# A change to a kernel

A Trainium2 kernel in raw Bass. Each change is traced through the code before it is run; then its result is given, and at the end why.

## The inputs

From the reference program:

~~~python
kernel_name = 'mk_pixart_seq_d4_seqx_r8_2205f4'
~~~

The reference program's inputs, by name, type and shape:

~~~text
x: float32 [32, 128, 128]
cond_1024: float32 [32, 128]
ctx_1024: float32 [32, 77, 128]
mask_BxS2_bf1: bool [32, 77]
mask_SxS_bk0: bool [128, 128]
L0_xcond_adaLN_W: float32 [128, 1152]
L0_xcond_adaLN_b: float32 [1152]
L0_xcond_norm1_w: float32 [128]
L0_xcond_qkv_W: float32 [128, 384]
L0_xcond_attn_out_W: float32 [128, 128]
L0_xcond_normc_w: float32 [128]
L0_xcond_cq_W: float32 [128, 128]
L0_xcond_ck_W: float32 [128, 128]
L0_xcond_cv_W: float32 [128, 128]
L0_xcond_co_W: float32 [128, 128]
L0_xcond_norm2_w: float32 [128]
L0_xcond_mlp_W1: float32 [128, 512]
L0_xcond_mlp_b1: float32 [512]
L0_xcond_mlp_W2: float32 [512, 128]
L0_xcond_mlp_b2: float32 [128]
L1_xcond_ln_gamma: float32 [128]
L1_xcond_ln_beta: float32 [128]
L1_xcond_Wq: float32 [128, 128]
L1_xcond_Wk: float32 [128, 128]
L1_xcond_Wv: float32 [128, 128]
L1_xcond_router_W: float32 [384, 3]
L1_xcond_router_b: float32 [3]
L1_xcond_e_w1: float32 [3, 384, 256]
L1_xcond_e_b1: float32 [3, 256]
L1_xcond_e_w2: float32 [3, 256, 128]
L1_xcond_e_b2: float32 [3, 128]
L1_xcond_gate_w1: float32 [384, 128]
L1_xcond_gate_b1: float32 [128]
L1_xcond_gate_w2: float32 [128, 128]
L1_xcond_gate_b2: float32 [128]
L1_xcond_out_w: float32 [128, 128]
L1_xcond_out_b: float32 [128]
L2_xcond_Wq: float32 [128, 128]
L2_xcond_bq: float32 [128]
L2_xcond_Wkv: float32 [128, 256]
L2_xcond_bkv: float32 [256]
L2_xcond_Wp: float32 [128, 128]
L2_xcond_bp: float32 [128]
L2_xcond_Wss_q: float32 [128, 256]
L2_xcond_bss_q: float32 [256]
L2_xcond_Wss_kv: float32 [128, 256]
L2_xcond_bss_kv: float32 [256]
L3_xcond_ln1_g: float32 [128]
L3_xcond_ln1_b: float32 [128]
L3_xcond_aff1_w: float32 [128, 256]
L3_xcond_aff1_b: float32 [256]
L3_xcond_ln2_g: float32 [128]
L3_xcond_ln2_b: float32 [128]
L3_xcond_aff2_w: float32 [128, 256]
L3_xcond_aff2_b: float32 [256]
L3_xcond_sa_qw: float32 [128, 128]
L3_xcond_sa_qb: float32 [128]
L3_xcond_sa_kw: float32 [128, 128]
L3_xcond_sa_kb: float32 [128]
L3_xcond_sa_vw: float32 [128, 128]
L3_xcond_sa_vb: float32 [128]
L3_xcond_sa_ow: float32 [128, 128]
L3_xcond_sa_ob: float32 [128]
L3_xcond_ca_qw: float32 [128, 128]
L3_xcond_ca_qb: float32 [128]
L3_xcond_ca_kw: float32 [128, 128]
L3_xcond_ca_kb: float32 [128]
L3_xcond_ca_vw: float32 [128, 128]
L3_xcond_ca_vb: float32 [128]
L3_xcond_ca_ow: float32 [128, 128]
L3_xcond_ca_ob: float32 [128]
L3_xcond_ffn_w1: float32 [128, 512]
L3_xcond_ffn_b1: float32 [512]
L3_xcond_ffn_w2: float32 [512, 128]
L3_xcond_ffn_b2: float32 [128]
~~~

## The kernel

This version passes the check below. Parts that the changes do not touch are left out, as marked.

~~~python
from contextlib import ExitStack
import numpy as np
import concourse.bass as bass
from concourse import mybir
F32 = mybir.dt.float32
F32R = mybir.dt.float32r
BF16 = mybir.dt.bfloat16
U8 = mybir.dt.uint8
U32 = mybir.dt.uint32
ALU = mybir.AluOpType
ACT = mybir.ActivationFunctionType
AX_X = mybir.AxisListType.X
B, S, D = 32, 128, 128
NH, HD = 16, 8
NG, NJ, TILE = 4, 4, 32
# ... lines 16 to 21 left out
QUAD = 4
# ... lines 23 to 51 left out
PHASES = [(0, 2 * NB), (2 * NB, NQ)]
# ... lines 53 to 55 left out
        self.engine, self.met = engine, {}
    def wait_ge(self, sem, value):
        if value > self.met.get(id(sem), 0):
            self.engine.wait_ge(sem, value)
            self.met[id(sem)] = value
class Layer:
    def __init__(self, name, first, nk, mask):
        self.name, self.first, self.nk, self.mask = name, first, nk, mask
        self.rope = name == "l0"
        self.gated = name in ("l0", "l0c")
        self.wq, self.wk, self.wv, self.wo = (f"{name}_{s}" for s in "qkvo")
LAYERS = [Layer("l0", 0, S, "qk"), Layer("l0c", NB, SK, "kv"),
          Layer("l2", 2 * NB, SK, None), Layer("l3s", 3 * NB, S, None), Layer("l3c", 4 * NB, SK, None)]
def layer_of(q):
    return LAYERS[q // NB]
# ... lines 71 to 76 left out
def norms():
    found = []
    for phase, (lo, hi) in enumerate(PHASES):
        for q in range(lo, hi):
# ... lines 81 to 96 left out
NORM_AT = [{it.slot: it for it in NORMS if (it.q >= 2 * NB) == bool(phase)} for phase in range(2)]
# ... lines 98 to 100 left out
def slots_of(it):
    n, (lo, hi) = it.index - A_NORMS, (4 * q for q in PHASES[it.q >= 2 * NB])
    if 0 <= n < 4:
        return [lo - 16 + n // 2] * QUAD, lo - 16 + n // 2, (lo - 14, lo - 14, lo - 12, lo - 10)[n]
    if n in (4, 5, 6):
        return [(lo - 9, lo - 8, lo - 8)[n - 4]] * QUAD, (lo - 7, lo - 7, lo - 3)[n - 4], (lo - 6, lo - 5, lo - 3)[n - 4]
    last = it.slot - (2 if it.family else 3)
    if last < lo + 3 or it.slot > hi:
# ... lines 109 to 139 left out
def build(nc, a, out_x):
    with ExitStack() as ctx:
# ... lines 142 to 217 left out
        scores = psum("scores", [128, NG, 512])
        row_scores = psum("row_scores", [128, 2, 512])
        quad_bank, av_bank = psum("quads", [128, 512]), psum("weighed", [128, 512])
        banks = [scores[:, j, :] for j in range(NG)] + [row_scores[:, j, :] for j in range(2)] + [quad_bank[:, :], av_bank[:, :]]
        weighed_cols, max_cols = slice(0, 2 * S), slice(2 * S, 3 * S)
        ld = {key: sem("ld_" + key) for key in ["mask_qk", "mask_kv", "ctx", "neg_row", "rows", "gate_rows"]
# ... lines 224 to 238 left out
        negmax_turned, max_rounded, max_split, nblk_done = (sem(s) for s in ("negmax_turned", "max_rounded", "max_split", "nblk_done"))
        scores_done, shifted, exp_done, av_done = sem("scores_done"), sem("shifted"), sem("exp_done"), sem("av_done")
        nat_done, rden_done, attn_done = sem("nat_done"), sem("rden_done"), sem("attn_done")
# ... lines 242 to 248 left out
        r_keys_mm, r_keys, r_scores, r_max, r_sub, r_exp, r_sum, r_rec, r_p = (
            sem("r_" + s) for s in ("keys_mm", "keys", "scores", "max", "sub", "exp", "sum", "rec", "p"))
# ... lines 251 to 262 left out
        def affine(it):
            seqs = slice(it.c * QUAD, (it.c + 1) * QUAD)
# ... lines 265 to 319 left out
        def first_layer_at(t, hi):
            c, rest = divmod(t - 4 * hi, 2)
            return c if rest == 0 and 0 <= c < NB else None
        def folding_at(t, hi):
            return t - 4 * hi - 5 if 0 <= t - 4 * hi - 5 < FOLDING else None
        def second_layer_at(t, hi):
            c, rest = divmod(t - 4 * hi - 3, 2)
            return c if rest == 0 and 0 <= c < NB else None
        def k_bank(q):
            return quad_bank[:, :] if q else scores[:, 1, :]
        def rope_by_pool(q, which):
            return layer_of(q).rope and (q, which) != (0, 1)
        def mod_bank(c):
            return row_scores[:, 1, :] if c < 2 else scores[:, 0, :]
        def pair_landed(m):
            return ld[f"pair{m % PAIRS}"], 16 * 2 * len(PARTS) * (m // PAIRS + 1)
        def keys_of(m, nk):
            return k_ring[m % PAIRS].rearrange("p j k -> p (j k)")[:, 0:NJ * 2 * nk].rearrange("p (j k) -> p j k", j=NJ)
        def q_ready(q):
            return (rope_done, 2 * q + 1) if layer_of(q).rope else (q_done, q - NB + 1)
# ... lines 340 to 347 left out
        def turned_bank(it):
            return quad_bank[:, :] if turned_in_quads(it) else scores[:, 1, :]
        def out_bank(q):
            return scores[:, 1, :] if q + 2 in (2 * NB, 2 * NB + 1, NQ, NQ + 1) else quad_bank[:, :]
        def q_by_act(q):
            return NB <= q < 2 * NB or q >= 2 * NB + 1
        def first_quad(n):
            return any(4 * lo <= n < 4 * lo + 4 for lo, _ in PHASES)
        def from_end(n):
            return min(4 * hi - n for _, hi in PHASES if n < 4 * hi)
        def score_banks(n, h):
            return row_scores[:, :, :] if h and n % 2 and from_end(n) <= 5 else scores[:, 2 * h:2 * h + 2, :]
        def row_banks(n, h):
            return scores[:, 2:4, :] if h == 0 and first_quad(n) else row_scores[:, :, :]
        def row_banks_read(n, h):
            return max_done, 2 * n + h - (1 if first_quad(n) else 0)
        def k_ready(q):
            return (rope_done, 2 * q + 2) if layer_of(q).rope else (k_done, q - NB + 1)
# ... lines 366 to 398 left out
        mlp_banks, mlp_out_bank = [scores[:, 2, :], scores[:, 3, :], row_scores[:, 0, :], row_scores[:, 1, :]], av_bank[:, :]
        mlp_t = [four(1, i) for i in range(2)]
        def tensor_program(e):
            w = Waits(e)
            def spread_live():
                w.wait_ge(ld["const"], 16)
                w.wait_ge(dve_setup, DVE_AT["live32"])
                e.matmul(av_bank[:, 0:S], W["ones"][0:TILE, :], live32, start=True, stop=True).then_inc(pe_setup, 1)
# ... lines 407 to 413 left out
            def gates_and_context():
                w.wait_ge(dve_setup, DVE_AT["live_diag"])
                for i in range(3):
                    at = (3 * i + 2) * D
                    e.matmul(av_bank[0:B, i * D:(i + 1) * D], condT, W["l0_ada"][:, at:at + D], start=True, stop=True)
                e.transpose(av_bank[0:SK, 3 * D:3 * D + B], neg_bk[:, :], ident[0:B, 0:B])
                e.matmul(av_bank[:, 3 * D + B:3 * D + 2 * B], W["ones"][0:B, :], live_diag[:, :], start=True,
                         stop=True).then_inc(pe_setup, 1)
            def keep_busy(times, bank):
                for _ in range(times):
                    e.matmul(bank, ident, W["ones"], start=True, stop=True)
            w.wait_ge(ld["const"], 16)
            keep_busy(4, scores[:, 2, 0:128])
            spread_live()
            keep_busy(3, scores[:, 2, 0:128])
# ... lines 429 to 446 left out
            def project_q(q, seqs=slice(0, QUAD)):
                layer = layer_of(q)
                at = slice(seqs.start * S, seqs.stop * S)
                w.wait_ge(L(layer.wq), 16)
                xn_ready(q)
                mm = e.matmul(quad_bank[:, at], W[layer.wq], xn[q % 3][:, at], start=True, stop=True)
                if seqs.stop == QUAD:
                    mm.then_inc(proj_q, 1)
            def project_k(q, seqs=slice(0, QUAD)):
                layer = layer_of(q)
                at = slice(seqs.start * layer.nk, seqs.stop * layer.nk)
                if layer.name == "l2":
                    w.wait_ge(ln_done, NORM_OF["l2k", q].index + 1)
                elif layer.name in ("l0c", "l3c"):
                    w.wait_ge(ld["ctx"], 16)
                mm = e.matmul(k_bank(q)[:, at], W[layer.wk], kv_source(q)[:, at], start=True, stop=True)
                if seqs.stop == QUAD:
                    mm.then_inc(proj_k, 1)
            def project_v(q):
                layer = layer_of(q)
                w.wait_ge(act_setup, ACT_AT["l0mod1"])
                for s in range(QUAD):
                    mm = e.matmul(scores[0:layer.nk, 0, s * D:(s + 1) * D],
                                  kv_source(q)[:, s * layer.nk:(s + 1) * layer.nk], W[layer.wv], start=True, stop=True)
                mm.then_inc(proj_v, 1)
            def project_out(q):
                w.wait_ge(attnT_done, QUAD * (q + 1))
                for s in range(QUAD):
                    mm = e.matmul(out_bank(q)[:, s * D:(s + 1) * D], attnT[q % 2][:, s * S:(s + 1) * S],
                                  W[layer_of(q).wo], start=True, stop=True)
                mm.then_inc(wo_done, 1)
            def mask_rows(n, h, opens):
                if layer_of(n // QUAD).mask == "qk":
                    w.wait_ge(dve_setup, DVE_AT["neg_qk"])
                    w.wait_ge(act_setup, ACT_AT["ident_bf"])
                    if opens:
                        w.wait_ge(*row_banks_read(n, h))
                    for i in range(2):
                        at = slice(TILE * (2 * h + i), TILE * (2 * h + i + 1))
                        for c in range(NG):
                            mm = e.matmul(row_banks(n, h)[TILE * c:TILE * (c + 1), i, :], ident_bf[at, at],
                                          neg_qk[at, c, :].unsqueeze(1).to_broadcast([TILE, NJ, S]), start=opens,
                                          stop=not opens, skip_group_check=True, tile_position=(TILE * (2 * h + i), TILE * c))
                    if not opens:
                        mm.then_inc(rows_done, 1)
            def rows(n, h):
                q, s = divmod(n, QUAD)
                layer, cols = layer_of(q), NJ * layer_of(q).nk
                masked_after = layer.mask == "qk" and h == 0
                w.wait_ge(kblk_r_done, n + 1)
                w.wait_ge(qr_done, q + 1)
                w.wait_ge(*row_banks_read(n, h))
                if layer.mask == "kv":
                    w.wait_ge(ld["neg_row"], 64)
                    w.wait_ge(act_setup, ACT_AT["ones_bf"])
                    b = n % B
                    for i in range(2):
                        g = 2 * h + i
                        e.matmul(row_banks(n, h)[:, i, 0:cols], ones_bf[TILE * g:TILE * g + 1, :],
                                 neg_row[TILE * g:TILE * g + 1, b:b + 1, :].to_broadcast([1, NJ, SK]),
                                 start=True, stop=False, skip_group_check=True, tile_position=(TILE * g, 0))
                for i in range(2):
                    at = slice(TILE * (2 * h + i), TILE * (2 * h + i + 1))
                    mm = e.matmul(row_banks(n, h)[:, i, 0:cols], qr[q % 3][at, s * S:(s + 1) * S], kblk_r[n % 2][at, 0:cols],
                                  start=layer.mask is None or masked_after, stop=not masked_after, skip_group_check=True,
                                  tile_position=(TILE * (2 * h + i), 0))
                mm.then_inc(rows_in if masked_after else rows_done, 1)
# ... lines 514 to 519 stand in the diff
                w.wait_ge(exp_done, 2 * n - 1)
                w.wait_ge(act_setup, ACT_AT["neg_kq"])
                for c in range(NG):
                    for g in (2 * h, 2 * h + 1):
                        at = slice(TILE * g, TILE * (g + 1))
                        mm = e.matmul(scores[TILE * c:TILE * (c + 1), g, :], ident_bf[at, at],
                                      neg_kq[at, c, :].unsqueeze(1).to_broadcast([TILE, NJ, S]), start=not h, stop=bool(h),
                                      skip_group_check=True, tile_position=(TILE * g, TILE * c))
                if h:
                    mm.then_inc(shifted, 1)
            def exact(n):
                q, s = divmod(n, QUAD)
                layer, nk = layer_of(q), layer_of(q).nk
                if from_end(n) <= 5:
                    w.wait_ge(exp_done, 2 * n - 1)
                    w.wait_ge(max_done, 2 * (n + from_end(n)))
                else:
                    w.wait_ge(exp_done, 2 * n)
                m, half = divmod(n, 2)
                w.wait_ge(*pair_landed(m))
                for j in range(NJ):
                    for g in range(NG):
                        at = slice(TILE * g, TILE * (g + 1))
                        mm = e.matmul(score_banks(n, g // 2)[0:nk, g % 2, j * S:(j + 1) * S],
                                      keys_of(m, nk)[at, j, half * nk:(half + 1) * nk].bitcast(F32R),
                                      q_ring[m % PAIRS][at, j, half * S:(half + 1) * S].bitcast(F32R),
                                      start=j == 0 and (layer.mask != "qk" or g >= 2), stop=False, skip_group_check=True,
                                      tile_position=(TILE * g, 0))
                mm.then_inc(scores_done, 1)
            def shift(n, h):
                q, s = divmod(n, QUAD)
                nk = layer_of(q).nk
                masked_after = h and layer_of(q).mask == "qk"
                w.wait_ge(nblk_done, q + 1)
                w.wait_ge(act_setup, ACT_AT["select"])
                for i in range(2):
                    at = slice(TILE * (2 * h + i), TILE * (2 * h + i + 1))
                    mm = e.matmul(score_banks(n, h)[0:nk, i, :], select[at, s, 0:nk], nblk[q % 2][at, :], start=False, stop=not masked_after,
                                  skip_group_check=True, tile_position=(TILE * (2 * h + i), 0))
                if not masked_after:
                    mm.then_inc(shifted, 1)
            def weigh(n):
                q, s = divmod(n, QUAD)
                nk = layer_of(q).nk
                w.wait_ge(exp_done, 2 * n + 2)
                w.wait_ge(v_done, q + 1)
                w.wait_ge(nat_done, n)
                for g in range(NG):
                    i2, i1 = divmod(g, 2)
                    for j in range(NJ):
                        at = q % 2 * VCOLS + (s * NH + g * NJ + j) * TILE + (0 if i1 else 16)
                        mm = e.matmul(av_bank[TILE * j:TILE * j + TILE, i2 * S:(i2 + 1) * S], v[0:nk, at:at + TILE],
                                      p[n % 2][0:nk, g * NJ + j, :], start=i1 == 0, stop=i1 == 1, skip_group_check=True,
                                      tile_position=(0, TILE * j))
                mm.then_inc(av_done, 1)
            def first_layer(phase, c, hi, chunks=range(4)):
                weight, in_done, act_done = (("l0_w1", mlp_in, mlp_act), ("l3_w1", ffn_in, ffn_act))[phase]
                w.wait_ge(L(weight), 16)
                w.wait_ge(max_done, 8 * hi)
                w.wait_ge(exp_done, 8 * hi - (2 if chunks.stop == 2 else 0))
                w.wait_ge(ln_done, NORM_OF[("l0m", "l3f")[phase], hi - NB + c].index + 1)
                for f in chunks:
                    w.wait_ge(act_done, 4 * (c - 1) + f + 1)
                    e.matmul(mlp_banks[f], W[weight][:, f * 128:(f + 1) * 128], quad(normT, c), start=True,
                             stop=True).then_inc(in_done, 1)
            def second_layer(phase, c, hi):
                weight, act_done, out_done, freed = (("l0_w2", mlp_act, mlp_out, mlp_read), ("l3_w2", ffn_act, ffn_out, ffn_x))[phase]
                w.wait_ge(nat_done, 4 * hi)
                w.wait_ge(freed, c)
                w.wait_ge(act_done, 4 * c + 4)
                for s in range(QUAD):
                    for k in range(4):
                        mm = e.matmul(mlp_out_bank[:, s * D:(s + 1) * D], mlp_h[c % 2][k][:, s * S:(s + 1) * S],
                                      W[weight][:, k * D:(k + 1) * D], start=(k == 0), stop=(k == 3))
                mm.then_inc(out_done, 1)
            def attention(phase, first=-16, last=None):
                lo, hi = PHASES[phase]
                end = 4 * hi + TAIL if last is None else 4 * lo + last
                jobs, quads, norm_at = range(4 * lo, 4 * hi), range(lo, hi), NORM_AT[phase]
                def scores_read(t):
                    qi, cl = divmod(t, QUAD)
                    if t in norm_at and not turned_in_quads(norm_at[t]):
                        w.wait_ge(*turned_read(norm_at[t]))
                    if cl == 2 and qi - 2 in quads and qi >= hi:
                        w.wait_ge(wo_read, qi - 1)
                    if cl == 2 and qi + 1 in quads:
                        w.wait_ge(v_done, qi + 2)
                def quads_read(t):
                    qi, cl = divmod(t, QUAD)
                    if cl == 0 and qi + 2 in quads and qi + 2 != 0:
                        if layer_of(qi + 2).rope:
                            w.wait_ge(rope_half, 4 * (qi + 2) + 4)
                        else:
                            w.wait_ge(k_done, qi + 2 - NB + 1)
                    if cl == 1 and qi + 3 in quads and layer_of(qi + 3).name == "l3c":
                        w.wait_ge(raw_done, (qi + 3) % NB + 1)
                    if t in norm_at and turned_in_quads(norm_at[t]):
                        w.wait_ge(*turned_read(norm_at[t]))
                    if cl == 2 and qi - 2 in quads and qi < hi:
                        w.wait_ge(wo_read, qi - 1)
                    if cl == 3 and qi + 3 in quads:
                        if layer_of(qi + 3).rope:
# ... lines 622 to 638 stand in the diff
                        w.wait_ge(exp_done, early)
                        project_v(qi + 1)
                    if t in norm_at and not turned_in_quads(norm_at[t]):
                        w.wait_ge(exp_done, early)
                        turn_normed(norm_at[t])
                    if t == -2 * QUAD:
                        project_k(0)
# ... lines 646 to 664 stand in the diff
                    if t + 5 in jobs:
                        mask_rows(t + 5, 1, True)
                    if t in (4 * lo, 4 * lo + 1):
                        w.wait_ge(max_done, 8 * lo + 8)
                    if masked:
                        scores_read(t - 1)
                        mask_scores(t, 0)
                    if t + 5 in jobs:
                        rows(t + 5, 1)
                    scores_read(t - 1)
# ... lines 675 to 710 stand in the diff
                        first_prototypes(t - 4 * hi)
                    if t == -11:
                        modulate(range(2, 9))
                    if t == -8:
                        gates_and_context()
                    if t == -7:
                        w.wait_ge(act_setup, ACT_AT["l0mod1"])
                        keep_busy(5, scores[:, 0, 0:128])
                    c = first_layer_at(t, hi)
                    if c is not None:
                        first_layer(phase, c, hi, range(0 if c else 2, 4))
                    if second_layer_at(t, hi) is not None:
                        second_layer(phase, second_layer_at(t, hi), hi)
                    if phase == 0 and folding_at(t, hi) is not None:
                        fold_weights(folding_at(t, hi))
            def first_prototypes(slot):
                if slot == 11:
                    w.wait_ge(exp_done, 16 * NB)
                    w.wait_ge(wo_read, 2 * NB)
                    w.wait_ge(fold_done, FOLDING)
                    project_keys(0)
                if slot == 12:
                    turn_nx(0)
                if slot == 13:
                    prototype_scores(0)
                if slot == 14:
                    turn_weights(0)
                if slot == 15:
                    w.wait_ge(ln_done, A_NORMS)
                    evidence(0)
                if slot == 17:
                    evidence_logits(0)
                    project_keys(1)
# ... lines 744 to 829 left out
            def routed():
# ... lines 831 to 900 left out
                keep_busy(4, scores[:, 1, 0:128])
# ... lines 902 to 937 left out
        def vector_program(e):
# ... lines 939 to 958 left out
            def setup_rope():
                w.wait_ge(pe_setup, PE_AT["live"])
                for table, src in ((cos_live, W["rope_cos"]), (sin_live, W["rope_sin"])):
                    e.tensor_tensor(table[:, 0, :], av_bank[:, 0:S], src, ALU.mult).then_inc(dve_setup, 1)
                e.tensor_scalar(dead_bc, av_bank[:, 0:S], -1.0, 1.0, ALU.mult, ALU.add).then_inc(dve_setup, 1)
# ... lines 964 to 993 left out
            def setup_gates():
                w.wait_ge(pe_setup, PE_AT["kv"])
                w.wait_ge(ld["gate_rows"], 16)
                e.tensor_tensor(gates, av_bank[0:B, 0:3 * D].rearrange("p (g d) -> p g d", g=3), gate_rows,
                                ALU.add).then_inc(dve_setup, 1)
                e.tensor_copy(neg_kb[:, :], av_bank[0:SK, 3 * D:3 * D + B]).then_inc(dve_setup, 1)
                e.tensor_copy(live_bc[:, :], av_bank[:, 3 * D + B:3 * D + 2 * B]).then_inc(dve_setup, 1)
# ... lines 1001 to 1038 left out
            def row_max(n, h):
                q, s = divmod(n, QUAD)
                nk = layer_of(q).nk
                w.wait_ge(rows_done, 2 * n + h + 1)
                w.wait_ge(max_split, q - 1)
                e.tensor_reduce(negmax[q % 2][:, 2 * h:2 * h + 2, s * NJ:(s + 1) * NJ],
                                row_banks(n, h)[:, :, 0:NJ * nk].rearrange("p g (j k) -> p g j k", j=NJ), AX_X, ALU.max,
                                negate=True).then_inc(max_done, 1)
            def spread_max(q):
                w.wait_ge(negmax_turned, q + 1)
                w.wait_ge(shifted, 8 * (q - 1))
                e.tensor_tensor(nblk[q % 2][:, :].rearrange("p (j s) -> p j s", j=NJ),
                                av_bank[:, max_cols].unsqueeze(1).to_broadcast([128, NJ, S]),
                                W["row_head"].unsqueeze(2).to_broadcast([128, NJ, S]), ALU.mult).then_inc(nblk_done, 1)
            def turn_blocks(n):
                w.wait_ge(av_done, n + 1)
                w.wait_ge(attn_done, n - 1)
                e.transpose(nat[n % 2][:, :, :].rearrange("p c (i s) -> p (c i) s", i=NG),
                            av_bank[:, weighed_cols].rearrange("p (i b s) -> p b i s", i=2, b=NG)).then_inc(nat_done, 1)
            def invert(n):
                w.wait_ge(nat_done, n + 1)
# ... lines 1060 to 1077 left out
            def gated_perceptron(c, hi):
                t = mlp_t[c % 2]
                w.wait_ge(mlp_out, c + 1)
                w.wait_ge(nat_done, 4 * hi)
                w.wait_ge(mlp_added, c - 1)
                w.wait_ge(ld["rows"], 16)
# ... lines 1084 to 1114 left out
            def take_folded(k):
                out = bank_x
                w.wait_ge(fold_mm, k + 1)
                if k == 0:
# ... lines 1119 to 1121 left out
                    w.wait_ge(ld["rows"], 16)
# ... lines 1123 to 1170 left out
            def attention(phase, first=-16, last=None):
                lo, hi = PHASES[phase]
                end = 4 * hi + TAIL if last is None else 4 * lo + last
                jobs, quads, norm_at = range(4 * lo, 4 * hi), range(lo, hi), NORM_AT[phase]
                def stats(t):
                    for k, (it, seqs) in enumerate(STATS_AT.get((phase == 1, t), ())):
                        seqs = seqs[1:] if k == 0 and gap_stats(t) else seqs
                        if seqs:
                            take_stats(it, seqs)
                def gap_stats(t):
                    return t in jobs and layer_of(t // QUAD).nk != S and t % QUAD < 2 and (phase == 1, t) in STATS_AT
                def deferred(t):
                    return t in jobs and t + 1 in jobs and layer_of(t // QUAD).nk != S
                def own_affine(t):
                    if t in norm_at and not norm_at[t].family and not affine_by_act(norm_at[t]):
                        scale_normed(norm_at[t])
                def own_residual(t):
                    qi, cl = divmod(t, QUAD)
                    if cl == 2 and qi - 2 in quads and not sum_by_pool(qi - 2):
                        residual(qi - 2)
                for t in range(4 * lo + first, end):
                    qi, cl = divmod(t, QUAD)
                    masked = t in jobs and layer_of(qi).mask == "qk"
                    wide = t in jobs and layer_of(qi).nk == S
                    if t + 5 in jobs:
                        row_max(t + 5, 1)
                    if deferred(t - 1):
                        own_affine(t - 1)
                        own_residual(t - 1)
                    if t - 2 in jobs:
                        invert(t - 2)
                    if t - 3 in jobs:
                        turn_back(t - 3)
# ... lines 1204 to 1209 stand in the diff
                        rotate(qi + 2, 1)
                    if cl == 3 and qi + 3 in quads and layer_of(qi + 3).rope:
                        rotate(qi + 3, 0)
                    if wide:
                        stats(t)
                    if not masked and cl == 3 and qi + 1 in quads:
                        spread_max(qi + 1)
                    if t in norm_at and norm_at[t].family and not affine_by_act(norm_at[t]):
# ... lines 1218 to 1227 stand in the diff
                        own_affine(t)
                    if not wide:
                        stats(t)
                    if not wide and not deferred(t):
                        own_residual(t)
                    if cl == 3 and qi + 3 in quads and not layer_of(qi + 3).rope and not q_by_act(qi + 3):
                        take_q(qi + 3)
                    if t == -13:
                        setup_rope()
                    if t == -12:
                        setup_modulation()
                        setup_context_mask()
                    if t == -10:
                        setup_row_mask()
                    if t == -7:
                        setup_gates()
                    if t == -4:
                        setup_column_mask()
                    if phase == 0 and last is None:
                        if t == 4 * hi + 13:
                            softmax_max(0)
                            softmax_divide(0)
                        if t == 4 * hi + 17:
                            routed_stats(2)
                            router_max(0)
                    c = second_layer_at(t, hi)
                    if c is not None and phase == 0:
                        gated_perceptron(c, hi)
                    elif c is not None:
                        perceptron(c)
                    if phase == 0 and t == 4 * hi + 4:
                        prepare_folding()
                    if phase == 0 and folding_at(t, hi) is not None:
# ... lines 1261 to 1387 left out
        def scalar_program(e):
# ... lines 1389 to 1431 left out
            def round_k(q):
                cols = QUAD * layer_of(q).nk
# ... lines 1434 to 1440 left out
            def scale_and_shift(it):
                scale, shift, ready, value = affine(it)
# ... lines 1443 to 1448 left out
                for s in range(QUAD):
                    at = slice(s * it.n, (s + 1) * it.n)
                    done = e.activation(norm_target(it)[:, at], turned_bank(it)[:, at], ACT.Identity, bias=shift[:, s:s + 1],
                                        scale=scale[:, s:s + 1])
                done.then_inc(ln_done, 1)
            def take_k(q):
                layer = layer_of(q)
                cols = QUAD * layer.nk
# ... lines 1457 to 1459 left out
                if layer.mask == "kv":
# ... lines 1461 to 1484 left out
            def round_max(q):
                w.wait_ge(max_done, 8 * q + 8)
                w.wait_ge(negmax_turned, q)
                e.copy(max_parts[:, :, 0, :], negmax[q % 2][:, :, :]).then_inc(max_rounded, 1)
            def take_v(q):
                nk = layer_of(q).nk
# ... lines 1491 to 1494 left out
                e.copy(v[0:nk, at:at + VCOLS].rearrange("p (h c) -> p h c", c=TILE)[:, :, 0:HD],
                       scores[0:nk, 0, :].rearrange("p (h d) -> p h d", d=HD)).then_inc(v_done, 1)
            def exponentiate(n, h):
                layer, nk, b = layer_of(n // QUAD), layer_of(n // QUAD).nk, n % B
                hide = neg_kb[:, b:b + 1] if layer.mask == "kv" else 0.0
# ... lines 1500 to 1505 left out
                e.activation(p[n % 2][0:nk, 8 * h:8 * h + 8, :],
                             score_banks(n, h)[0:nk].rearrange("p g (j q) -> p (g j) q", j=NJ), ACT.Exp,
# ... lines 1508 to 1539 left out
            def attention(phase, first=-16, last=None):
                lo, hi = PHASES[phase]
                end = 4 * hi + TAIL if last is None else 4 * lo + last
                jobs, quads, norm_at = range(4 * lo, 4 * hi), range(lo, hi), NORM_AT[phase]
                for t in range(4 * lo + first, end):
# ... lines 1545 to 1550 left out
                    if t in jobs:
# ... lines 1552 to 1556 left out
                    if t in jobs:
                        exponentiate(t, 1)
                    if cl == 0 and qi + 2 in quads and not layer_of(qi + 2).rope:
# ... lines 1560 to 1644 left out
        def pool_program(e):
# ... lines 1646 to 1658 left out
            def split_q(q):
                w.wait_ge(qr_done, q + 1)
                if q:
                    w.wait_ge(*pair_landed(2 * q - 2))
                    w.wait_ge(*pair_landed(2 * q - 1))
                e.tensor_tensor(q_low, q_of[q % 2], qr[q % 3][:, :].bitcast(F32), ALU.subtract).then_inc(q_split, 1)
            def split_k(q):
                cols = QUAD * layer_of(q).nk
                w.wait_ge(k_rounded, q + 1)
                if q:
                    w.wait_ge(*pair_landed(2 * q - 2))
                    w.wait_ge(*pair_landed(2 * q - 1))
                e.tensor_tensor(k_low[:, 0:cols], k_of[q % 2][:, 0:cols], k_high[:, 0:cols].bitcast(F32),
                                ALU.subtract).then_inc(k_split, 1)
            def spread_k(n):
                q, s = divmod(n, QUAD)
                nk = layer_of(q).nk
# ... lines 1676 to 1678 left out
                e.tensor_tensor(kblk_r[n % 2][:, 0:NJ * nk].rearrange("p (j k) -> p j k", j=NJ),
                                k_of[q % 2][:, s * nk:(s + 1) * nk].unsqueeze(1).to_broadcast([128, NJ, nk]),
                                W["own_head"].unsqueeze(2).to_broadcast([128, NJ, nk]), ALU.mult).then_inc(kblk_r_done, 1)
# ... lines 1682 to 1698 left out
            def shift_normed(it):
                _, shift, ready, value = affine(it)
# ... lines 1701 to 1706 left out
                e.tensor_tensor(by_seq(norm_target(it)), by_seq(hat[:, 0:it.cols]),
                                shift.unsqueeze(2).to_broadcast([128, QUAD, it.n]), ALU.add).then_inc(ln_done, 1)
# ... lines 1709 to 1711 left out
                                ALU.subtract).then_inc(max_split, 1)
            def normalise(n):
                w.wait_ge(rden_done, n + 1)
                w.wait_ge(attnT_done, n - 1)
                e.tensor_tensor(attn[n % 2][:, :].rearrange("p (k d) -> p k d", d=HD),
                                nat[n % 2][:, :, :].rearrange("p i (k c) -> p (i k) c", c=16)[:, :, 0:HD],
                                rden[n % 2][:, :].unsqueeze(2).to_broadcast([128, NH, HD]), ALU.mult).then_inc(attn_done, 1)
            def add_rows(c, row, done):
                xs = x[:, c * QUAD:(c + 1) * QUAD, :]
                e.tensor_tensor(xs, xs, R[row].unsqueeze(1).to_broadcast([128, QUAD, D]), ALU.add).then_inc(done, 1)
            def add_gated(q):
                w.wait_ge(wo_read, q + 1)
                w.wait_ge(ln_xhat, NORM_OF[layer_of(q).name, q].index + 1)
                xs = quad(x, q % NB)
                e.tensor_tensor(xs, xs, gated[q % 2][:, :], ALU.add).then_inc(x_gated, 1)
            def add_out(q):
                w.wait_ge(wo_read, q + 1)
                w.wait_ge(x_biased, q - 2 * NB + 1)
                xs = quad(x, q % NB)
                e.tensor_tensor(xs, xs, gated[q % 2][:, :], ALU.add).then_inc(x_summed, 1)
            def attention(phase, first=-16, last=None):
                lo, hi = PHASES[phase]
                end = 4 * hi + TAIL if last is None else 4 * lo + last
                jobs, quads, norm_at = range(4 * lo, 4 * hi), range(lo, hi), NORM_AT[phase]
                for t in range(4 * lo + first, end):
                    qi, cl = divmod(t, QUAD)
                    if cl == 0 and qi + 2 in quads and rope_by_pool(qi + 2, 0):
                        add_rotated(qi + 2, 0)
                    if cl == 1 and qi + 2 in quads and rope_by_pool(qi + 2, 1):
                        add_rotated(qi + 2, 1)
                    if t + 7 in jobs:
                        spread_k(t + 7)
                    if cl == 2 and qi + 1 in quads:
# ... lines 1745 to 1753 stand in the diff
                        normalise_x(it)
                        if it.kind == "l3f":
                            w.wait_ge(ln_xhat, it.index + 1)
                            add_rows(it.c, "l3_b2", ffn_biased)
                    if cl == 1 and qi in quads and not layer_of(qi).gated:
                        layer = layer_of(qi)
                        w.wait_ge(bias_done, 1)
                        if layer.name == "l3c":
                            w.wait_ge(raw_turned, qi % NB + 1)
                        else:
                            w.wait_ge(ln_xhat, NORM_OF[layer.name, qi].index + 1)
                        add_rows(qi % NB, layer.name + "_ob", x_biased)
                    if cl == 3 and qi - 2 in quads and layer_of(qi - 2).gated:
                        add_gated(qi - 2)
                    if cl == 3 and qi - 2 in quads and sum_by_pool(qi - 2):
                        add_out(qi - 2)
                    if phase == 1 and t == 4 * lo + 3:
                        gate_delta(NB - 1)
                    if phase == 1 and t == 4 * lo + 7:
                        add_delta(NB - 1)
                    if phase == 0 and t in (4 * hi + 11, 4 * hi + 15):
                        routed_x((t - 4 * hi - 11) // 4)
                    if phase == 0 and second_layer_at(t, hi) is not None:
                        add_perceptron(second_layer_at(t, hi))
            def routed_x(i):
                hat_x, xs = xh[i % 2][:, :, :], x[:, i * QUAD:(i + 1) * QUAD, :]
                w.wait_ge(r_rstd, i + 1)
                w.wait_ge(r_turned, i - 1)
                w.wait_ge(ln_turned, A_NORMS)
                e.tensor_tensor(hat_x, xs, r_mv[i % 2][:, :, 0:1].to_broadcast([128, QUAD, D]), ALU.subtract).then_inc(r_centred, 1)
                w.wait_ge(r_centred, i + 1)
                e.tensor_tensor(hat_x, hat_x, r_rst[i % 2][:, :].unsqueeze(2).to_broadcast([128, QUAD, D]),
                                ALU.mult).then_inc(r_xhat, 1)
# ... lines 1787 to 1816 left out
        def sync_program(e):
# ... lines 1818 to 1826 left out
            for c in range(1, NB):
                seqs = slice(c * QUAD, (c + 1) * QUAD)
# ... lines 1829 to 1836 left out
            e.dma_start(rows_bc[:, :, :], a["rows"].unsqueeze(0).to_broadcast([128, len(ROWS), D])).then_inc(ld["rows"], 16)
# ... lines 1838 to 1852 left out
            def stack_pair(m):
                q, half = divmod(m, 2)
                nk = layer_of(q).nk
                q_at, k_at = (slice(2 * half * n, 2 * (half + 1) * n) for n in (S, nk))
# ... lines 1857 to 1860 left out
                for x, (of_q, of_k) in enumerate(PARTS):
                    k_src = k_low if of_k else k_high[:, :].bitcast(F32)
                    e.dma_start(keys_of(m, nk)[x:128:NJ, :, :], k_src[:, k_at]).then_inc(landed, 16)
# ... lines 1864 to 1885 left out
            for c in range(NB):
                seqs = slice(c * QUAD, (c + 1) * QUAD)
# ... lines 1888 to 1931 left out
def kernel(**inputs):
# ... lines 1933 to 1981 left out
    arrays["rows"] = np.ascontiguousarray(np.stack([p[n] for n in ROWS]))
# ... lines 1983 to 1986 left out
    mask = i["mask_SxS_bk0"].view(np.uint8)
    mask = np.stack([m.reshape(NG, TILE, S).transpose(1, 0, 2) for m in (mask, mask.T)], axis=1)
    arrays["mask_qk"] = np.ascontiguousarray(np.tile(mask.reshape(TILE, -1), (NG, 1))).view(np.uint32)
# ... lines 1990 to 1997 left out
~~~

## The check

Each version is built for the chip and then run in the instruction-level simulator with its race detector on. The run must end, and the outputs must be finite and agree with the reference within bounds. A version can fail by a data race, a semaphore race, a deadlock, NaN or inf, wrong values, a read of memory that it has not written, or a refusal by the build. The simulator fills memory that was never written with NaN and refuses most reads of bytes that still belong to an earlier tile. The race detector takes semaphore waits and drains, with what follows from them, as order. Queue order serves between TensorE's matmuls and transposes, except in the row-tile case below; on another engine it does not order a compute instruction's write after an earlier compute instruction's read, whatever the distance. It also counts as data races, when nothing orders them, two engines on one PSUM bank and 32-partition quadrant, reads included; two matmuls from different row tiles of one tiling mode into one bank and quadrant; and two Pool instructions in which different Q7 cores both read or both write the same 16 partitions, the cores being counted from each operand's start partition. A wait on an engine's compute instruction covers its earlier compute instructions. Most reads of SBUF or PSUM bytes last written under another tensor's name are refused, padding included.

## Change 1, to the kernel above

~~~diff
--- before.py
+++ after.py
@@ -514,6 +514,8 @@
             def turn_max(q):
                 w.wait_ge(max_split, q + 1)
                 w.wait_ge(act_setup, ACT_AT["ident_bf"])
+                if q:
+                    w.wait_ge(nat_done, 4 * q - (2 if layer_of(q - 1).mask == "qk" else 1))
                 e.matmul(av_bank[:, max_cols], max_parts[:, :, :, :].rearrange("p g h c -> p (g h c)"), ident_bf[:, :],
                          start=True, stop=True).then_inc(negmax_turned, 1)
             def mask_scores(n, h):
@@ -622,17 +624,6 @@
                             w.wait_ge(rope_half, 4 * (qi + 3) + 2)
                         else:
                             w.wait_ge(q_done, qi + 3 - NB + 1)
-                def is_wide(t):
-                    return t in jobs and layer_of(t // QUAD).nk == S
-                def quad_ahead(qi, cl):
-                    for back in range(1, QUAD + 1):
-                        quads_read(QUAD * qi + cl - back)
-                    if cl == 0 and qi + 2 in quads:
-                        project_k(qi + 2, slice(0, 2))
-                    if cl == 2 and qi - 2 in quads:
-                        project_out(qi - 2)
-                    if cl == 3 and qi + 3 in quads:
-                        project_q(qi + 3, slice(0, QUAD if layer_of(qi).rope else 2))
                 def quad_work(t, qi, cl):
                     early = max(min(2 * t + 1, 8 * hi), 8 * lo)
                     if cl == 2 and qi + 1 in quads:
@@ -646,19 +637,18 @@
                     if cl in (0, 3) or t in norm_at or cl == 1 and qi + 3 in quads or cl == 2 and qi - 2 in quads:
                         for back in range(1, QUAD + 1):
                             quads_read(t - back)
-                    rest = slice(2 if is_wide(t) else 0, QUAD)
                     if cl == 0 and qi + 2 in quads and t != -2 * QUAD:
-                        project_k(qi + 2, rest)
+                        project_k(qi + 2)
                     if cl == 1 and qi + 3 in quads and layer_of(qi + 3).name == "l3c":
                         turn_x(qi + 3)
                     if t in norm_at and turned_in_quads(norm_at[t]):
                         turn_normed(norm_at[t])
-                    if cl == 2 and qi - 2 in quads and not is_wide(t):
+                    if cl == 2 and qi - 2 in quads:
                         if qi >= hi:
                             w.wait_ge(exp_done, early)
                         project_out(qi - 2)
-                    if cl == 3 and qi + 3 in quads and not (is_wide(t) and layer_of(qi).rope):
-                        project_q(qi + 3, rest)
+                    if cl == 3 and qi + 3 in quads:
+                        project_q(qi + 3)
                 for t in range(4 * lo + first, end):
                     qi, cl = divmod(t, QUAD)
                     masked = t in jobs and layer_of(qi).mask == "qk"
@@ -675,36 +665,25 @@
                     if t in jobs:
                         exact(t)
                         shift(t, 0)
-                        if not is_wide(t):
-                            shift(t, 1)
-                    if is_wide(t):
-                        quad_ahead(qi, cl)
                         shift(t, 1)
-                    if phase == 1 and t in (4 * lo - 2, 4 * lo - 1):
-                        keep_busy(4, av_bank[:, 0:128])
-                    if t + 6 in jobs:
-                        rows(t + 6, 0)
                     if masked:
-                        mask_rows(t + 6, 0, False)
                         mask_scores(t, 1)
                         if cl == 3 and qi + 1 in quads:
                             w.wait_ge(nblk_done, qi + 2)
-                    if masked or is_wide(t) and cl == 2:
-                        quad_work(t, qi, cl)
-                        if t - 1 in jobs:
-                            weigh(t - 1)
-                    else:
-                        if t == 4 * hi:
-                            first_layer(phase, 0, hi, range(2))
-                        if t - 1 in jobs:
-                            weigh(t - 1)
-                        if t + 6 in jobs:
-                            mask_rows(t + 6, 0, False)
-                        if t in (-6, -4, -3):
-                            keep_busy(3, scores[:, 0, 0:128])
-                        if cl == 3 and qi + 1 in quads:
-                            turn_max(qi + 1)
-                        quad_work(t, qi, cl)
+                    if phase == 1 and t in (4 * lo - 2, 4 * lo - 1):
+                        keep_busy(4, av_bank[:, 0:128])
+                    if t == 4 * hi:
+                        first_layer(phase, 0, hi, range(2))
+                    if t - 1 in jobs:
+                        weigh(t - 1)
+                    if t + 6 in jobs:
+                        rows(t + 6, 0)
+                        mask_rows(t + 6, 0, False)
+                    if t in (-6, -4, -3):
+                        keep_busy(3, scores[:, 0, 0:128])
+                    if not masked and cl == 3 and qi + 1 in quads:
+                        turn_max(qi + 1)
+                    quad_work(t, qi, cl)
                     if masked and cl == 2 and qi + 1 in quads:
                         turn_max(qi + 1)
                     if phase == 0 and last is None:
@@ -1204,6 +1183,8 @@
                     if gap_stats(t):
                         it, seqs = STATS_AT[phase == 1, t][0]
                         take_stats(it, seqs[0:1])
+                    if t - 1 in jobs:
+                        turn_blocks(t - 1)
                     if t + 6 in jobs:
                         row_max(t + 6, 0)
                     if cl == 0 and qi + 2 in quads and layer_of(qi + 2).rope:
@@ -1218,10 +1199,6 @@
                         scale_normed(norm_at[t])
                     if wide:
                         own_residual(t)
-                    if masked and cl == 2 and qi + 1 in quads:
-                        w.wait_ge(negmax_turned, qi + 2)
-                    if t - 1 in jobs:
-                        turn_blocks(t - 1)
                     if masked and cl == 2 and qi + 1 in quads:
                         spread_max(qi + 1)
                     if not deferred(t):
@@ -1745,9 +1722,12 @@
                         split_max(qi + 1)
                     if t - 2 in jobs:
                         normalise(t - 2)
-                    if cl == 3 and qi + 2 in quads:
-                        split_q(qi + 2)
-                        split_k(qi + 2)
+                    if t == 4 * lo - 5:
+                        split_q(lo)
+                        split_k(lo)
+                    if cl == 0 and qi + 1 in quads and qi + 1 != lo:
+                        split_q(qi + 1)
+                        split_k(qi + 1)
                     if t - 1 in norm_at and not affine_by_act(norm_at[t - 1]):
                         shift_normed(norm_at[t - 1])
                     for it in XHAT_AT.get((phase == 1, t), ()):
~~~

### Trace

1. The hunks, in order.
- PE `turn_max`: new wait `nat_done >= 4*q - (2 or 1)` for q > 0, before the write to `av_bank[:, max_cols]`.
- PE helpers: `is_wide` and `quad_ahead` go, and with them the early half projections into `quad_bank`.
- PE `quad_work`: `project_k`, `project_q` and `project_out` become whole and unconditional.
- PE main loop: both `shift` calls run together. Then come `mask_scores(t, 1)`, the `nblk_done` wait, `weigh(t-1)`, `rows(t+6, 0)`, `mask_rows`, unmasked `turn_max`, `quad_work`, and masked `turn_max`.
- DVE: `turn_blocks(t-1)` moves before `row_max(t+6, 0)`. The explicit `negmax_turned` wait goes.
- Pool: splits for q > lo move from t = 4q-5 to t = 4q-4. The one for lo stays at 4lo-5.

2. Does the new constant match the last `weigh` ahead of `turn_max(q)`? Masked case: t = 4q-2, and `weigh(4q-3)` has been issued. `turn_blocks(4q-3)` raises `nat_done` to 4q-2, the waited value. Unmasked case: t = 4q-1, `weigh(4q-2)` has been issued, and its turn gives 4q-1, which again matches. The formula takes the mask of `layer_of(q - 1)`, the quad holding t, so q = NB is masked and correct. For q = 2*NB, t = 4lo-1 lies outside phase 1's jobs, so `masked` is false. `l0c` has mask "kv", giving 4lo-1, which phase 0's 4lo turns already meet. For q = 0 the wait is skipped: no job has been turned, and `max_split` already follows `max_done >= 8`, hence the DVE setup reads of `av_bank` at t = -7. The PE write therefore no longer meets a DVE read of `weighed_cols`.

3. Can the next `weigh` write `av_bank` while `spread_max` reads `max_cols`? The Trainium skill's PSUM page makes a shared bank and quadrant a collision even at disjoint columns. `weigh(n)` waits `nat_done >= n`, and `turn_blocks` now precedes `spread_max`, so that wait no longer covers the spread.
Masked: at cl 3, `w.wait_ge(nblk_done, qi + 2)` stands ahead of `weigh(t - 1)` and requires `spread_max(qi+1)`.
Unmasked: the spread is at t = 4q-1. The next `weigh` is at PE iteration 4q (4q+1 for a phase's first quad), after `shift(4q, 0)`, whose `w.wait_ge(nblk_done, q + 1)` requires the same spread. Both cases are ordered.

4. Does DVE need the deleted `negmax_turned` wait? `spread_max` itself has `w.wait_ge(negmax_turned, q + 1)`. The deleted wait formerly kept `turn_max` ahead of `turn_blocks`. That order is now reversed by the wait of step 2, so retaining it would have formed a cycle. Its removal is consistent.

5. Is there a cycle over `turn_blocks(t-1)`? It needs `av_done >= t` and `attn_done >= t-2`. The second is `normalise(t-3)` at Pool iteration t-1, fed by `invert(t-3)` at DVE iteration t-1.
For the first, PE passes `rows(t+5, 1)`, `scores_read(t-1)`, `exact(t)`, the shifts and `weigh(t-1)`. `scores_read(t-1)` needs norms, residuals or `v_done` from t-1; the DVE work among these comes before `turn_blocks`. `exact(t)` near the end needs `max_done >= 8hi`: the last maximum, `row_max(4hi-1, 1)`, is at DVE t = 4hi-6, and the first `exact` that needs it is at 4hi-5. The masked cl 3 `nblk_done` is produced at DVE cl 2. No cycle appears here.

6. Can the later PE work stall DVE? At DVE t, `row_max(t+6, 0)` follows `turn_blocks(t-1)`, and on PE `rows(t+6, 0)` follows `weigh(t-1)`, the same order. `rows(t+6, 0)` needs `max_done >= 2(t+6)`, met by `row_max(t+5, 1)` at the top of DVE t; the first quad needs one less. In masked cl 2, DVE may run `own_residual` before `spread_max`, and PE issues `project_out` in `quad_work` before `turn_max`. In unmasked cl 3, `turn_max` needs only `turn_blocks(t-1)`, already past. PE then reaches `project_q`, which the DVE rotation may need before `spread_max`. The chains advance.

7. Do the moved matmuls overwrite live banks? The whole `project_k` and `project_q` follow the loop `quads_read(t - back)` for four slots, and cl 0, cl 3 and residual cl 2 trigger it. At cl 0 slot t-1 contributes `rope_half` or `q_done`; at cl 3 slots t-1 and t-3 contribute `wo_read` and the k read. Both default to `stop == QUAD`, so `proj_q` and `proj_k` still rise once per quad.
`project_v` into `scores[:, 0]` waits `exp_done >= 2t+1`; the `shift(t, 0)` that feeds it comes before `quad_work`. The next `exact` is preceded by `scores_read`, with its `v_done` wait.

8. Do `rows(t+6, 0)` and the adjacent `mask_rows` race across row tiles? Bank i is written by row tile i in both (`TILE * (2 * h + i)` with h = 0), so queue order serves. Opening h = 1 work waits `row_banks_read`. `rows` uses `scores[:, 2:4]` only for the first quad, at t from 4lo-6 to 4lo-3, when no `exact` runs. Late `score_banks` in `row_scores` starts at five jobs from the end; `rows(t+6, 0)` exists only seven or more from it.

9. Is each split issued once? For lo: 4lo-5, cl 3. For lo+1: 4lo, cl 0. For a middle q: 4q-4. For hi-1: 4hi-8. At t = 4lo-4 the test `qi + 1 != lo` blocks a repeat. So `q_split` and `k_split` count as before.
Lateness: `exact(4q)` needs its pair four slots later. `spread_k(4q+3)` precedes the split in the same Pool iteration, and `spread_k(4q+4)` at 4q-3 serves `rows` at PE 4q-2. The reuse of `q_low` and `k_low` is held by `pair_landed(2q-2)` and `pair_landed(2q-1)`.

10. One possible loss of cover: could a later `k_of[q%2]` write be ordered only by `kblk_r_done`? `split_k(q)` formerly preceded `spread_k(4q+3)` and now follows it, so such a wait would no longer cover that read. The waits of `take_k`, the rotation and `add_rotated` are left out, as is the value of `PAIRS`. The printed `k_split` increment offers a direct wait, but no printed line settles its use. This remains open and is not a demonstrated fault.

11. Does the earlier `turn_blocks` overwrite a live `nat`? From a phase's third job on, `nat[(t-1)%2]` was last used by job t-3. `attn_done >= t-2` covers `normalise(t-3)`, which itself waited on `rden_done` after `invert(t-3)`. The slot is free.

12. No printed line yields a fault. The riskiest new access is `weigh` after `turn_max`, beside the spread's read of `av_bank`; `nblk_done` closes it in both layouts, and the new `nat_done` value closes the opposite direction. The remaining doubt is the unseen reuse waits behind the later splits, where a data race would be the likeliest failure. The forecast is a pass.

Verdict before the run: it passes the check (chance of passing: 77 in 100).

### Result

The version passed the check. It also gave the right result on a Trainium2 chip.

## Why change 1 passed

A near version failed with a data race:

~~~text
PsumBankConflict: PSUM bank conflict (core 0): PE WRITE(weighed) and the earlier DVE READ(weighed) both use PSUM bank 7, partitions 0-31, and nothing orders them: the earlier instruction is DVE instruction #94 and engine PE is only synchronized with DVE instructions through #92.
Prior Instruction I-11102 : DVE StreamTranspose wait:S[av_done]>=2 out=[dt.float32@nat1_set:[[256, 128], [1, 256]]] in=[dt.float32@weighed_set:[[512, 128], [32, 4], [128, 2], [1, 32]]]  update:S[nat_done]++1
[cut]
~~~

From that version to this one:

~~~diff
--- before.py
+++ after.py
@@ -515,4 +515,6 @@
                 w.wait_ge(max_split, q + 1)
                 w.wait_ge(act_setup, ACT_AT["ident_bf"])
+                if q:
+                    w.wait_ge(nat_done, 4 * q - (2 if layer_of(q - 1).mask == "qk" else 1))
                 e.matmul(av_bank[:, max_cols], max_parts[:, :, :, :].rearrange("p g h c -> p (g h c)"), ident_bf[:, :],
                          start=True, stop=True).then_inc(negmax_turned, 1)
@@ -1198,6 +1200,4 @@
                     if wide:
                         own_residual(t)
-                    if masked and cl == 2 and qi + 1 in quads:
-                        w.wait_ge(negmax_turned, qi + 2)
                     if masked and cl == 2 and qi + 1 in quads:
                         spread_max(qi + 1)
~~~

The risky place is the turn of the maxima, where `turn_max` writes `av_bank[:, max_cols]` while `turn_blocks` reads `av_bank[:, weighed_cols]`. The columns are disjoint, but they share a PSUM bank and quadrants. That DVE read no longer follows a wait on `negmax_turned`, and the line that orders it is the added `w.wait_ge(nat_done, 4 * q - (2 if layer_of(q - 1).mask == "qk" else 1))`.

The near version lacked that line. Its message names a DVE StreamTranspose with `wait:S[av_done]>=2`, writing `nat1_set`: this is `turn_blocks(1)`. The PE writer is not named, but is likely `turn_max(1)`, issued at t = 2 after `weigh(1)`. `weigh(2)` is excluded by its own `nat_done >= 2`. Without the line, `turn_max(1)` was ordered mainly by `max_split >= 2`, which likely reaches back through `max_done >= 16` to `row_max(7, 1)`. DVE issues that before `turn_blocks(1)`, which fits "only synchronized with DVE instructions through #92" against #94.

With the line, q = 1 waits for `nat_done >= 2`, exactly the count after `turn_blocks(1)`. Where quad q-1 is unmasked, the wait is for 4q-1, the count after `turn_blocks(4q-2)`.

The other direction, `spread_max` reading before the next `weigh` writes, is held by `nblk_done`. The deciding rule, one bank and quadrant, is in the check and the message; that disjoint columns still collide is stated on the Trainium skill's PSUM page.

The trace in hindsight. The forecast was right. Steps 2 and 3 decided it, closing both directions on `av_bank`, and the near run confirms step 2's hazard.

Step 4 is false in "retaining it would have formed a cycle": the removed wait stood after the relocated `turn_blocks`, immediately before `spread_max`, which makes the same wait for q+1. It was redundant (not run).

Step 3's "no longer covers" is false for masked quads: there `turn_blocks` preceded `spread_max` before the change too.

Step 6's "`turn_max` needs only `turn_blocks(t-1)`" is false: it also waits on `max_split` and `ident_bf`.

Step 10 left `k_of` reuse open on omitted lines; the simulator pass settles that no race was reported there, not which wait prevents it.

To carry over. When a PSUM read moves across another engine's write to the same bank, check that the writer waits on a count that includes that read, even at disjoint columns, and check the reverse direction separately.
